# A change to a kernel

A Trainium2 kernel in Tile for eight cores. Each change is traced through the code before it is run; then its result is given, and at the end why.

## The inputs

From the reference program:

~~~python
kernel_name = 'mk_seq_preln_d1_jaxref_r8_8e1583'
~~~

The reference program's inputs, by name, type and shape, before any split over the cores:

~~~text
L0_attn_x: bfloat16 [16, 256, 128]
L0_attn_Wq: bfloat16 [128, 128]
L0_attn_bq: bfloat16 [128]
L0_attn_Wk: bfloat16 [128, 128]
L0_attn_bk: bfloat16 [128]
L0_attn_Wv: bfloat16 [128, 128]
L0_attn_bv: bfloat16 [128]
L0_attn_Wo: bfloat16 [128, 128]
L0_attn_bo: bfloat16 [128]
L0_ffn_Wg: bfloat16 [128, 8]
L0_ffn_Ws1: bfloat16 [128, 256]
L0_ffn_Ws3: bfloat16 [128, 256]
L0_ffn_Ws2: bfloat16 [256, 128]
L0_ffn_We1: bfloat16 [8, 128, 256]
L0_ffn_We3: bfloat16 [8, 128, 256]
L0_ffn_We2: bfloat16 [8, 256, 128]
~~~

## The kernel

This version passes the check below.

~~~python
import numpy as np
from concourse import mybir
BF = mybir.dt.bfloat16
HF = mybir.dt.float16
F32 = mybir.dt.float32
ACT = mybir.ActivationFunctionType
OP = mybir.AluOpType
ET = mybir.EngineType
H, DH, S, D, FF, E = 16, 8, 256, 128, 256, 8
SCALE = 1.0 / float(np.sqrt(DH))
def input_shard_spec():
    return {"L0_attn_x": (("core_a", "core_b", "hbm"), None, None)}
def _constants():
    p = np.arange(128)
    t = np.arange(2)
    pos = (2 * p[None, :] + t[:, None]).reshape(-1).astype(np.float32)
    inv = (1.0 / 10000.0 ** (np.arange(0, DH, 2, dtype=np.float32) / DH)).astype(np.float32)
    pair = (p % 8) // 2
    freq = np.where(pair % 2 == 0, inv[0], inv[2]).astype(np.float32)
    ang = freq[:, None] * pos[None, :]
    sign = np.where(p % 2 == 0, -1.0, 1.0).astype(np.float32)
    mask = np.zeros((128, 4), np.float32)
    mask[p, (p % 32) // 8] = 1.0
    return np.concatenate([np.eye(128, dtype=np.float32), mask, np.cos(ang), np.sin(ang) * sign[:, None]],
                          axis=1).astype(np.float16)
def kernel(tc, ins, outs):
    nc = tc.nc
    V, A, G, T, SP = nc.vector, nc.scalar, nc.gpsimd, nc.tensor, nc.sync
    x = ins["L0_attn_x"]
    out = outs[0]
    cb_d = nc.inline_tensor(_constants(), name="cb_tab")
    with tc.sbuf_pool(name="const", bufs=1) as cp, tc.sbuf_pool(name="work", bufs=2) as wp, \
            tc.psum_pool(name="pM", bufs=2) as pM, tc.psum_pool(name="pA", bufs=1) as pA, \
            tc.manual_schedule(engines={ET.PE, ET.Activation, ET.DVE, ET.Pool, ET.SP}):
        xs = cp.tile([128, 2, 2, 128], BF, name="xs")
        cb = cp.tile([128, 132], HF, name="cb")
        rope = cp.tile([128, 2, 256], HF, name="rope")
        W = {n: cp.tile([128, 128], BF, name="W" + n) for n in "qkvo"}
        brow = cp.tile([128, 4, 128], BF, name="brow")
        Wg = cp.tile([128, 8], BF, name="Wg")
        W1 = cp.tile([128, 9, 256], BF, name="W1")
        W3 = cp.tile([128, 9, 256], BF, name="W3")
        W2 = cp.tile([128, 9, 2, 128], BF, name="W2")
        def ldx(s):
            SP.dma_start(out=xs[:, s], in_=x[s, :, :].rearrange("(p t) d -> p t d", t=2))
        def ldw(n):
            SP.dma_start(out=W[n][:], in_=ins["L0_attn_W" + n][:, :])
        ldx(0)
        SP.dma_start(out=cb[:], in_=cb_d[:, 0:132])
        ldw("k")
        ldw("q")
        SP.dma_start(out=rope[:].rearrange("p a b -> p (a b)"), in_=cb_d[:, 132:644])
        ldw("v")
        ldx(1)
        ident = cb[:, 0:128]
        warm = cp.tile([128, 128], BF, name="warm")
        tiny = cp.tile([128, 4], F32, name="tiny")
        eps = cp.tile([128, 1], F32, name="eps")
        ones = cp.tile([128, 256], HF, name="ones")
        mhalf = cp.tile([128, 2], F32, name="mhalf")
        va = cp.tile([128, 2, 2, 16, 9], HF, name="va")
        mask = cp.tile([128, 4, 256], HF, name="mask")
        Wsw = {n: cp.tile([128, 128], BF, name="Wsw" + n) for n in "kq"}
        bsw = cp.tile([128, 2, 128], BF, name="bsw")
        V.memset(brow[:, 0:2], 0.0)
        V.memset(brow[:, 2:4], 0.0)
        for i, n in enumerate("kq"):
            G.dma_start(out=brow[0:1, i], in_=ins["L0_attn_b" + n][:].unsqueeze(0))
        SP.dma_start(out=brow[0:1, 2], in_=ins["L0_attn_bv"][:].unsqueeze(0))
        ldw("o")
        SP.dma_start(out=brow[0:1, 3], in_=ins["L0_attn_bo"][:].unsqueeze(0))
        SP.dma_start(out=Wg[:], in_=ins["L0_ffn_Wg"][:, :])
        SP.dma_start(out=W1[:, 8], in_=ins["L0_ffn_Ws1"][:, :])
        SP.dma_start(out=W3[:, 8], in_=ins["L0_ffn_Ws3"][:, :])
        SP.dma_start(out=W2[:, 8], in_=ins["L0_ffn_Ws2"][:, :].rearrange("(p c) d -> p c d", c=2))
        for h in range(2):
            es = slice(4 * h, 4 * h + 4)
            SP.dma_start(out=W1[:, es], in_=ins["L0_ffn_We1"][es].rearrange("e d f -> d e f"))
            SP.dma_start(out=W3[:, es], in_=ins["L0_ffn_We3"][es].rearrange("e d f -> d e f"))
            SP.dma_start(out=W2[:, es], in_=ins["L0_ffn_We2"][es].rearrange("e (p c) d -> p e c d", c=2))
        V.memset(warm[:], 0.0)
        V.memset(tiny[:], 1.0)
        V.memset(eps[:], 1e-5)
        V.memset(bsw[:], 0.0)
        V.memset(ones[:], 1.0)
        V.memset(mhalf[:], -0.5)
        V.memset(va[:, :, :, :, 8], 1.0)
        A.activation(tiny[:, 2:3], tiny[:, 0:1], ACT.Sqrt)
        def swap_w(n, eng):
            d2 = Wsw[n][:].rearrange("p (a b) -> p a b", b=2)
            s2 = W[n][:].rearrange("p (a b) -> p a b", b=2)
            for b in range(2):
                eng.tensor_copy(d2[:, :, b], s2[:, :, 1 - b])
        bd = bsw[0:1].rearrange("p i (a b) -> p i a b", b=2)
        bs = brow[0:1, 0:2].rearrange("p i (a b) -> p i a b", b=2)
        for b in range(2):
            G.tensor_copy(bd[:, :, :, b], bs[:, :, :, 1 - b])
        swap_w("k", G)
        G.tensor_copy(mask[:], cb[:, 128:132].unsqueeze(2).to_broadcast([128, 4, 256]))
        def pm(name="pm"):
            return pM.tile([128, 512], F32, name="pm")
        warm4 = warm[:].unsqueeze(1).to_broadcast([128, 4, 128])
        gt = [cp.tile([128, 2, 16], F32, name="gt%d" % s) for s in range(2)]
        rp = [cp.tile([128, 2, 8], F32, name="rp%d" % s) for s in range(2)]
        wps = pm()
        def warmup(n):
            for _ in range(n):
                T.matmul(wps[:], warm[:], warm4, start=True, stop=True)
        warmup(6)
        acc = [pA.tile([128, 512], F32, name="acc%d" % s) for s in range(2)]
        xn = [cp.tile([128, 2, 128], HF, name="xn%d" % s) for s in range(2)]
        xnT = [cp.tile([128, 256], HF, name="xnT%d" % s) for s in range(2)]
        rot = {n: [cp.tile([128, 256], HF, name="rot%s%d" % (n, s)) for s in range(2)] for n in "kq"}
        qm = cp.tile([128, 4, 256], HF, name="qm")
        qz = cp.tile([128, 16, 256], HF, name="qz")
        mv1 = [cp.tile([128, 2, 2], F32, name="mv1%d" % s) for s in range(2)]
        rs1 = [cp.tile([128, 2], F32, name="rs1%d" % s) for s in range(2)]
        def stats1(s):
            mv, rs = mv1[s], rs1[s]
            st = wp.tile([128, 2, 6], F32, name="st1")
            for t in range(2):
                V.bn_stats(st[:, t], xs[:, s, t])
            for t in range(2):
                V.bn_aggr(mv[:, t], st[:, t])
            if s == 0:
                sd = wp.tile([128, 2], F32, name="sd")
                A.activation(sd[:], mv[:, :, 1], ACT.Sqrt, bias=eps[:])
                A.activation(tiny[:, 3:4], tiny[:, 0:1], ACT.Exp)
                V.reciprocal(rs[:], sd[:])
            else:
                ve = wp.tile([128, 2], F32, name="ve")
                V.tensor_scalar(ve[:], mv[:, :, 1], 1e-5, None, OP.add)
                G.tensor_tensor(rs[:], ve[:], mhalf[:], OP.pow)
        def norm1(s):
            for t in range(2):
                V.tensor_scalar(xn[s][:, t], xs[:, s, t], mv1[s][:, t, 0:1], rs1[s][:, t:t + 1], OP.subtract, OP.mult)
        def trans(src, dst, eng=None):
            p = pm()
            pb = p[:].bitcast(HF)
            for t in range(2):
                T.transpose(pb[:, t * 128:(t + 1) * 128], src(t), ident)
            if eng is A:
                A.copy(dst[:], pb[:, 0:256])
            else:
                V.tensor_copy(dst[:], pb[:, 0:256])
        def xT(s):
            trans(lambda t: xn[s][:, t], xnT[s])
        pp = {}
        def proj_b(n, s):
            i = "kq".index(n)
            p = pp[n, s] = pm() if s else acc[1 - i]
            T.matmul(p[:, 0:256], brow[:, i], ones[:], start=True, stop=False, skip_group_check=True)
        def proj_s(n, s):
            T.matmul(pp[n, s][:, 256:512], bsw[:, "kq".index(n)], ones[:], start=False, stop=False,
                     skip_group_check=True)
        def proj_w(n, s):
            p = pp[n, s]
            T.matmul(p[:, 0:256], W[n][:], xnT[s][:], start=False, stop=True, skip_group_check=True)
            T.matmul(p[:, 256:512], Wsw[n][:], xnT[s][:], start=False, stop=True, skip_group_check=True)
        rr = {}
        kc = cp.tile([128, 512], HF, name="kc")
        def ropem(n, s, a, b):
            if (n, s) not in rr:
                rr[n, s] = wp.tile([128, 2, 256], HF, name="r")
            r = rr[n, s]
            pv_ = (kc if (n, s) == ("k", 0) else pp[n, s])[:].rearrange("p (h c) -> p h c", h=2)
            V.tensor_tensor(r[:, :, a:b], pv_[:, :, a:b], rope[:, :, a:b], OP.mult)
        def ropea(n, s, a, b):
            r = rr[n, s]
            V.tensor_tensor(rot[n][s][:, a:b], r[:, 0, a:b], r[:, 1, a:b], OP.add)
        def qmask(jp):
            V.tensor_tensor(qm[:, 2 * jp:2 * jp + 2],
                            rot["q"][0][:].unsqueeze(1).to_broadcast([128, 2, 256]),
                            mask[:, 2 * jp:2 * jp + 2], OP.mult)
        def qgroup(g):
            r = slice(32 * g, 32 * g + 32)
            V.tensor_tensor(qz[r, 4 * g:4 * g + 4], rot["q"][1][r].unsqueeze(1).to_broadcast([32, 4, 256]),
                            mask[r], OP.mult)
        def vproj(s, eng=None):
            p = pm()
            for t in range(2):
                o = p[:, t * 128:(t + 1) * 128]
                T.matmul(o, ones[:, 0:128], brow[:, 2], start=(t == 0), stop=False, skip_group_check=True)
                T.matmul(o, xnT[s][:, t * 128:(t + 1) * 128], W["v"][:], start=False, stop=True,
                         skip_group_check=True)
            (A.copy if eng is A else V.tensor_copy)(
                va[:, s, :, :, 0:8], p[:, 0:256].rearrange("p (t h e) -> p t h e", t=2, h=16))
        oT = [cp.tile([128, 256], HF, name="oT%d" % s) for s in range(2)]
        xn2T = [cp.tile([128, 256], HF, name="xn2T%d" % s) for s in range(2)]
        xw = [cp.tile([128, 9, 256], BF, name="xw%d" % s) for s in range(2)]
        o_ = [cp.tile([128, 2, 16, 8], HF, name="o%d" % s) for s in range(2)]
        xn2 = [cp.tile([128, 2, 128], HF, name="xn2%d" % s) for s in range(2)]
        w = [cp.tile([128, 2, 8], HF, name="w%d" % s) for s in range(2)]
        wT = [cp.tile([16, 128], HF, name="wT%d" % s) for s in range(2)]
        wd = [nc.dram_tensor("wd%d" % s, [16, 128], HF) for s in range(2)]
        wB = [cp.tile([128, 2, 8, 128], HF, name="wB%d" % s) for s in range(2)]
        outsb = cp.tile([128, 2, 2, 128], BF, name="outsb")
        every = [cp.tile([128, 8, n], BF, name="every%d" % i) for i, n in enumerate((256, 128, 128))]
        pv = [acc[s][:, 0:288].rearrange("p (t h e) -> p t h e", t=2, h=16) for s in range(2)]
        st2 = {}
        def resid(p, s, t, first, stop):
            T.matmul(p, ident, xs[:, s, t], start=first, stop=False, skip_group_check=True)
            T.matmul(p, ones[:, 0:128], brow[:, 3], start=False, stop=False, skip_group_check=True)
            T.matmul(p, oT[s][:, t * 128:(t + 1) * 128], W["o"][:], start=False, stop=stop, skip_group_check=True)
        def m_rec(s):
            rc = wp.tile([128, 2, 16], F32, name="rc")
            V.reciprocal(rc[:], pv[s][:, :, :, 8])
            st2["rc", s] = rc
        def m_norm(s):
            rc = st2["rc", s]
            V.tensor_tensor(o_[s][:], pv[s][:, :, :, 0:8], rc[:].unsqueeze(3).to_broadcast([128, 2, 16, 8]),
                            OP.mult)
        def m_oT(s, eng=None):
            trans(lambda t: o_[s][:, t].rearrange("p h e -> p (h e)"), oT[s], eng)
        y_ = {}
        def m_wo(s):
            y_[s] = pA.tile([128, 2, 128], F32, name="acc%d" % s)
            for t in range(2):
                resid(y_[s][:, t], s, t, t == 0, True)
        def m_stats(s):
            p = y_[s][:].rearrange("p t d -> p (t d)")
            mv = wp.tile([128, 2, 2], F32, name="mv2")
            st = wp.tile([128, 2, 6], F32, name="st2")
            for t in range(2):
                V.bn_stats(st[:, t], p[:, t * 128:(t + 1) * 128])
            for t in range(2):
                V.bn_aggr(mv[:, t], st[:, t])
            ve = wp.tile([128, 2], F32, name="ve")
            V.tensor_scalar(ve[:], mv[:, :, 1], 1e-5, None, OP.add)
            rs = wp.tile([128, 2], F32, name="rs2")
            G.tensor_tensor(rs[:], ve[:], mhalf[:], OP.pow)
            st2["mv", s] = (mv, rs)
        def m_xn2(s):
            p = y_[s][:].rearrange("p t d -> p (t d)")
            mv, rs = st2["mv", s]
            if s == 1:
                nm = wp.tile([128, 2], F32, name="nm")
                V.scalar_tensor_tensor(nm[:], mv[:, :, 0], -1.0, rs[:], OP.mult, OP.mult)
                for t in range(2):
                    A.activation(xn2[s][:, t], p[:, t * 128:(t + 1) * 128], ACT.Identity, bias=nm[:, t:t + 1],
                                 scale=rs[:, t:t + 1])
                return
            for t in range(2):
                V.tensor_scalar(xn2[s][:, t], p[:, t * 128:(t + 1) * 128], mv[:, t, 0:1], rs[:, t:t + 1],
                                OP.subtract, OP.mult)
        def m_x2T(s, eng=None):
            trans(lambda t: xn2[s][:, t], xn2T[s], eng)
            V.tensor_scalar(xw[s][:, 8], xn2T[s][:], 1.0 / 3.0, None, OP.mult)
        def m_gate(s):
            pg = pm()
            for t in range(2):
                T.matmul(pg[:, t * 8:(t + 1) * 8], xn2T[s][:, t * 128:(t + 1) * 128], Wg[:],
                         start=(t == 0), stop=True, skip_group_check=True)
            st2["g", s] = pg
        def m_top2(s):
            pg = st2["g", s]
            g8 = gt[s][:, :, 0:8]
            if s == 0:
                eg = wp.tile([128, 16], F32, name="eg")
                A.activation(eg[:], pg[:, 0:16], ACT.Exp, scale=-1.0)
                e1 = wp.tile([128, 16], F32, name="e1")
                V.tensor_scalar(e1[:], eg[:], 1.0, None, OP.add)
                V.reciprocal(g8, e1[:].rearrange("p (t e) -> p t e", t=2))
            else:
                z0 = wp.tile([128, 16], F32, name="z0")
                V.tensor_scalar(z0[:], pg[:, 0:16], 1e-20, None, OP.is_lt)
                z = wp.tile([128, 16], F32, name="eg")
                V.scalar_tensor_tensor(z[:], pg[:, 0:16], -1e-20, z0[:], OP.is_gt, OP.mult)
                x1 = wp.tile([128, 16], F32, name="e1")
                V.scalar_tensor_tensor(x1[:], z[:], 2e-20, pg[:, 0:16], OP.mult, OP.add)
                sg = wp.tile([128, 16], F32, name="sg")
                A.activation(sg[:], x1[:], ACT.Silu)
                rx = wp.tile([128, 16], F32, name="rx")
                V.reciprocal(rx[:], x1[:])
                V.tensor_tensor(g8, sg[:].rearrange("p (t e) -> p t e", t=2),
                                rx[:].rearrange("p (t e) -> p t e", t=2), OP.mult)
            m8 = wp.tile([128, 2, 8], F32, name="m8")
            for t in range(2):
                V.max(m8[:, t], gt[s][:, t, 0:8])
            V.tensor_copy(rp[s][:, :, 0:2], m8[:, :, 0:2])
            den = wp.tile([128, 2], F32, name="den")
            V.tensor_tensor(den[:], m8[:, :, 0], m8[:, :, 1], OP.add)
            rep = wp.tile([128, 2, 16], F32, name="rep")
            for t in range(2):
                V.match_replace(rep[:, t], rp[s][:, t], gt[s][:, t], 0.0)
            d3 = wp.tile([128, 2], F32, name="d3")
            V.tensor_scalar(d3[:], den[:], 3.0, None, OP.mult)
            df = wp.tile([128, 2, 8], F32, name="df")
            V.tensor_tensor(df[:], g8, rep[:, :, 0:8], OP.subtract)
            rd = wp.tile([128, 2], F32, name="rd")
            V.reciprocal(rd[:], d3[:])
            V.tensor_tensor(w[s][:], df[:], rd[:].unsqueeze(2).to_broadcast([128, 2, 8]), OP.mult)
        def m_wT(s):
            p = pm()
            pb = p[:].bitcast(HF)
            T.transpose(pb[0:16, 0:128], w[s][:].rearrange("p t e -> p (t e)"), ident)
            A.copy(wT[s][:], pb[0:16, 0:128])
            SP.dma_start(out=wd[s][:, :], in_=wT[s][:])
            SP.dma_start(out=wB[s][:].rearrange("p t e n -> p (t e n)"),
                         in_=wd[s][:, :].flatten().unsqueeze(0).to_broadcast([128, 2048]))
        def x_pool(s, e0, e1, eng):
            for t in range(2):
                eng.tensor_tensor(xw[s][:, e0:e1, t * 128:(t + 1) * 128], wB[s][:, t, e0:e1],
                                  xn2T[s][:, t * 128:(t + 1) * 128].unsqueeze(1).to_broadcast([128, e1 - e0, 128]),
                                  OP.mult)
        def m_xw(s, ep):
            pw = pM.tile([128, 2, 256], F32, name="pm")
            for ei in range(2):
                for t in range(2):
                    e = 2 * ep + ei
                    T.matmul(pw[:, ei, t * 128:(t + 1) * 128], w[s][:, t, e:e + 1].to_broadcast([128, 128]),
                             ident, start=True, stop=True, skip_group_check=True)
            V.tensor_tensor(xw[s][:, 2 * ep:2 * ep + 2], pw[:],
                            xn2T[s][:].unsqueeze(1).to_broadcast([128, 2, 256]), OP.mult)
        stats1(0)
        norm1(0)
        proj_b("k", 0)
        proj_b("q", 0)
        xT(0)
        swap_w("q", V)
        stats1(1)
        G.memset(qz[:], 0.0)
        for s in range(2):
            for i in range(8):
                G.memset(gt[s][:, :, 8 + i:9 + i], -1.0 - i)
                if i < 6:
                    G.memset(rp[s][:, :, 2 + i:3 + i], -1.0 - i)
        proj_s("k", 0)
        proj_s("q", 0)
        warmup(1)
        proj_w("k", 0)
        proj_w("q", 0)
        A.copy(kc[:], pp["k", 0][:])
        ropem("q", 0, 0, 256)
        ropem("k", 0, 0, 128)
        ropea("q", 0, 0, 256)
        ropea("k", 0, 0, 128)
        qmask(0)
        ropem("k", 0, 128, 256)
        ropea("k", 0, 128, 256)
        qmask(1)
        norm1(1)
        vproj(0, A)
        warmup(5)
        units = [(0, kt, [(4 * g + 2 * jp + j) for g in (2 * gp, 2 * gp + 1) for j in range(2)])
                 for jp in range(2) for kt in range(2) for gp in range(2)]
        units += [(1, kt, list(range(4 * g, 4 * g + 4))) for g in range(4) for kt in range(2)]
        with tc.psum_pool(name="pS", bufs=2) as pS:
            ps_ = {}
            pe_ = {}
            def score(i):
                s, kt, hs = units[i]
                ps = pS.tile([128, 4, 256], F32, name="ps")
                ks = slice(kt * 128, (kt + 1) * 128)
                for a in range(2):
                    h = hs[2 * a]
                    if s == 0:
                        r = slice(32 * (h // 4), 32 * (h // 4) + 32)
                        T.matmul(ps[:, 2 * a:2 * a + 2], rot["k"][0][r, ks], qm[r, h % 4:h % 4 + 2],
                                 start=True, stop=True, tile_position=(r.start, 0))
                    else:
                        T.matmul(ps[:, 2 * a:2 * a + 2], rot["k"][1][:, ks], qz[:, h:h + 2], start=True, stop=True)
                ps_[i] = ps
            def expo(i):
                pe = wp.tile([128, 4, 256], BF, name="pe", bufs=3)
                A.activation(pe[:], ps_[i][:], ACT.Exp, scale=SCALE)
                pe_[i] = pe
            def pvmm(i):
                s, kt, hs = units[i]
                for a, h in enumerate(hs):
                    for qt in range(2):
                        T.matmul(pv[s][:, qt, h], pe_[i][:, a, qt * 128:(qt + 1) * 128],
                                 va[:, s, kt, h], start=(i % 8 == 0 and a + qt == 0),
                                 stop=(kt == 1), skip_group_check=True)
            def filler(i, n=3):
                s = units[i][0]
                for _ in range(n):
                    T.matmul(acc[s][:, 288:512].rearrange("p (a b) -> p a b", b=112), warm[:],
                             warm[:, 0:112].unsqueeze(1).to_broadcast([128, 2, 112]),
                             start=False, stop=True, skip_group_check=True)
            def F(i, n=2):
                return lambda: filler(i, n)
            pre = {0: [lambda: warmup(2)], 1: [lambda: warmup(2)]}
            extra = {
                0: [lambda: xT(1)],
                1: [lambda: proj_b("k", 1), lambda: proj_s("k", 1), lambda: proj_w("k", 1),
                    lambda: ropem("k", 1, 0, 256), lambda: ropea("k", 1, 0, 256)],
                2: [lambda: proj_b("q", 1), lambda: proj_s("q", 1), lambda: proj_w("q", 1),
                    lambda: ropem("q", 1, 0, 256), lambda: ropea("q", 1, 0, 256), lambda: qgroup(0)],
                3: [lambda: vproj(1), lambda: qgroup(1)],
                4: [F(3), lambda: qgroup(2)],
                5: [F(4), lambda: qgroup(3)],
                6: [F(5)],
                7: [F(6)],
                8: [lambda: m_rec(0), lambda: m_norm(0), lambda: m_oT(0)],
                9: [lambda: m_wo(0), lambda: m_stats(0)],
                11: [lambda: m_xn2(0)],
                12: [lambda: m_x2T(0)],
                13: [lambda: m_gate(0)],
                14: [lambda: m_top2(0)],
                15: [lambda: m_wT(0), lambda: m_xw(0, 0)],
            }
            score(0)
            score(1)
            for i in range(16):
                expo(i)
                for f in pre.get(i, ()):
                    f()
                if i + 2 < 16:
                    score(i + 2)
                if i > 0:
                    pvmm(i - 1)
                for f in extra.get(i, ()):
                    f()
            pvmm(15)
        A.activation(tiny[:, 2:3], tiny[:, 0:1], ACT.Silu)
        order = [(0, 0, 256, (e,)) for e in (8, 0, 1, 2, 3, 4, 5, 6, 7)]
        order += [(1, 0, 256, (8,))]
        for t in range(2):
            order += [(1, t * 128, 128, es) for es in ((0, 1), (2, 3), (4, 5), (6, 7))]
        NU = len(order)
        h1_, h3_, h_ = {}, {}, {}
        with tc.psum_pool(name="pH", bufs=2) as pH:
            def fill(i, Wt, src, name):
                s, n0, nt, es = order[i]
                p = pH.tile([128, 512], F32, name=name)
                v = p[:, 0:len(es) * 2 * nt].rearrange("p (e c n) -> p e c n", e=len(es), c=2)
                for ei, e in enumerate(es):
                    for c in range(2):
                        T.matmul(v[:, ei, c], Wt[:, e].rearrange("p (m c) -> p c m", c=2)[:, c],
                                 src(s, e)[:, n0:n0 + nt], start=True, stop=True, skip_group_check=True)
                return p
            def fill1(i):
                h1_[i] = fill(i, W1, lambda s, e: xn2T[s], "h1")
            def fill3(i):
                h3_[i] = fill(i, W3, lambda s, e: xw[s][:, e], "h3")
            def act(i):
                s, n0, nt, es = order[i]
                n = len(es) * 2 * nt
                sl = wp.tile([128, 512], BF, name="sl", bufs=3)
                A.activation(sl[:, 0:n], h1_[i][:, 0:n], ACT.Silu)
                h = wp.tile([128, 512], BF, name="h", bufs=3)
                V.tensor_tensor(h[:, 0:n], h3_[i][:, 0:n], sl[:, 0:n], OP.mult)
                h_[i] = h[:, 0:n].rearrange("p (e c n) -> p e c n", e=len(es), c=2)
            def ymm(i):
                s, n0, nt, es = order[i]
                for t in range(nt // 128):
                    tt = n0 // 128 + t
                    for ei, e in enumerate(es):
                        for c in range(2):
                            T.matmul(y_[s][:, tt], h_[i][:, ei, c, t * 128:(t + 1) * 128], W2[:, e, c],
                                     start=False, stop=(e == 7 and c == 1), skip_group_check=True)
            def send(k):
                s, t0, nt = ((0, 0, 2), (1, 0, 1), (1, 1, 1))[k]
                V.tensor_copy(outsb[:, s, t0:t0 + nt], y_[s][:, t0:t0 + nt])
                with tc.collective(replica_groups=[list(range(8))], shared_outs=[every[k][:]], sems=1) as cc:
                    (recv,) = cc.sems
                    inc = cc.remote_dma_broadcast_einops(
                        every[k][:], outsb[:, s, t0:t0 + nt].rearrange("p t d -> p (t d)"), remote_sem=recv,
                        repeat="R p f -> S p R f")
                    cc.wait_inc(recv, inc, acquire=[every[k][:]])
                o = out[:, :, :].rearrange("(r s) (p t) d -> s p r t d", s=2, t=2)[s]
                SP.dma_start(out=o[:, :, t0:t0 + nt], in_=every[k][:].rearrange("p r (t d) -> p r t d", t=nt))
            extra2 = {
                0: [lambda: m_oT(1, A)],
                1: [lambda: m_xw(0, 1), lambda: m_wo(1), lambda: m_stats(1)],
                3: [lambda: x_pool(0, 4, 6, G), lambda: m_xn2(1)],
                4: [lambda: m_x2T(1, A), lambda: x_pool(0, 6, 8, G)],
                5: [lambda: m_gate(1), lambda: m_top2(1)],
                7: [lambda: m_xw(1, 0)],
                8: [lambda: m_xw(1, 1)],
                9: [lambda: m_xw(1, 2), lambda: send(0)],
                10: [lambda: m_xw(1, 3)],
                14: [lambda: send(1)],
            }
            m_rec(1)
            m_norm(1)
            fill1(0)
            fill3(0)
            for i in range(NU):
                act(i)
                if i + 1 < NU:
                    fill1(i + 1)
                    fill3(i + 1)
                if i > 0:
                    ymm(i - 1)
                for f in extra2.get(i, ()):
                    f()
            ymm(NU - 1)
            send(2)
~~~

## The check

Each version is built for the chip and then run in the instruction-level simulator with its race detector on. The run must end, and the outputs must be finite and agree with the reference within bounds. A version can fail by a data race, a semaphore race, a deadlock, NaN or inf, wrong values, a read of memory that it has not written, or a refusal by the build. The simulator fills memory that was never written with NaN and refuses most reads of bytes that still belong to an earlier tile. Tile gives a tile its slot at its first write; tiles of one tag take their slots in the order in which the code first writes them, while other ready work may be reordered; a deadlock over slots is found when the kernel is built.

## Change 1, to the kernel above

~~~diff
--- before.py
+++ after.py
@@ -111,8 +111,8 @@
         xn = [cp.tile([128, 2, 128], HF, name="xn%d" % s) for s in range(2)]
         xnT = [cp.tile([128, 256], HF, name="xnT%d" % s) for s in range(2)]
         rot = {n: [cp.tile([128, 256], HF, name="rot%s%d" % (n, s)) for s in range(2)] for n in "kq"}
-        qm = cp.tile([128, 4, 256], HF, name="qm")
-        qz = cp.tile([128, 16, 256], HF, name="qz")
+        qz = [cp.tile([128, 16, 256], HF, name="qz%d" % s) for s in range(2)]
+        V.memset(qz[0][:, 0:4], 0.0)
         mv1 = [cp.tile([128, 2, 2], F32, name="mv1%d" % s) for s in range(2)]
         rs1 = [cp.tile([128, 2], F32, name="rs1%d" % s) for s in range(2)]
         def stats1(s):
@@ -146,42 +146,61 @@
         def xT(s):
             trans(lambda t: xn[s][:, t], xnT[s])
         pp = {}
-        def proj_b(n, s):
+        def proj_b(n):
             i = "kq".index(n)
-            p = pp[n, s] = pm() if s else acc[1 - i]
+            p = pp[n, 0] = acc[1 - i]
             T.matmul(p[:, 0:256], brow[:, i], ones[:], start=True, stop=False, skip_group_check=True)
-        def proj_s(n, s):
-            T.matmul(pp[n, s][:, 256:512], bsw[:, "kq".index(n)], ones[:], start=False, stop=False,
+        def proj_s(n):
+            T.matmul(pp[n, 0][:, 256:512], bsw[:, "kq".index(n)], ones[:], start=False, stop=False,
                      skip_group_check=True)
         def proj_w(n, s):
+            if s:
+                pp[n, s] = pm()
             p = pp[n, s]
-            T.matmul(p[:, 0:256], W[n][:], xnT[s][:], start=False, stop=True, skip_group_check=True)
+            T.matmul(p[:, 0:256], W[n][:], xnT[s][:], start=bool(s), stop=True, skip_group_check=True)
             T.matmul(p[:, 256:512], Wsw[n][:], xnT[s][:], start=False, stop=True, skip_group_check=True)
+        bcol = cp.tile([128, 4], F32, name="bcol")
+        bvc = cp.tile([128, 1], BF, name="bvc")
+        bo2 = cp.tile([128, 128], HF, name="bo2")
+        G.memset(bo2[:], 0.0)
+        def bias_cols():
+            p = pm()
+            rows = [brow[:, 0], bsw[:, 0], brow[:, 1], bsw[:, 1], brow[:, 2]]
+            for j, r in enumerate(rows):
+                T.matmul(p[:, j:j + 1], r, ones[:, 0:1], start=(j == 0), stop=True, skip_group_check=True)
+            V.tensor_copy(bcol[:], p[:, 0:4])
+            V.tensor_copy(bvc[:], p[:, 4:5])
+        def bias_out():
+            p = pm()
+            T.matmul(p[0:1, 0:128], bvc[:], W["o"][:], start=True, stop=False, skip_group_check=True)
+            T.matmul(p[0:1, 0:128], ones[:, 0:1], brow[:, 3], start=False, stop=True, skip_group_check=True)
+            V.tensor_copy(bo2[0:1], p[0:1, 0:128])
         rr = {}
         kc = cp.tile([128, 512], HF, name="kc")
         def ropem(n, s, a, b):
             if (n, s) not in rr:
                 rr[n, s] = wp.tile([128, 2, 256], HF, name="r")
             r = rr[n, s]
-            pv_ = (kc if (n, s) == ("k", 0) else pp[n, s])[:].rearrange("p (h c) -> p h c", h=2)
+            if s:
+                for h in range(2):
+                    V.scalar_tensor_tensor(r[:, h, a:b], pp[n, s][:, 256 * h + a:256 * h + b],
+                                           bcol[:, 2 * "kq".index(n) + h:2 * "kq".index(n) + h + 1],
+                                           rope[:, h, a:b], OP.add, OP.mult)
+                return
+            pv_ = (kc if n == "k" else pp[n, s])[:].rearrange("p (h c) -> p h c", h=2)
             V.tensor_tensor(r[:, :, a:b], pv_[:, :, a:b], rope[:, :, a:b], OP.mult)
         def ropea(n, s, a, b):
             r = rr[n, s]
             V.tensor_tensor(rot[n][s][:, a:b], r[:, 0, a:b], r[:, 1, a:b], OP.add)
-        def qmask(jp):
-            V.tensor_tensor(qm[:, 2 * jp:2 * jp + 2],
-                            rot["q"][0][:].unsqueeze(1).to_broadcast([128, 2, 256]),
-                            mask[:, 2 * jp:2 * jp + 2], OP.mult)
-        def qgroup(g):
+        def qgroup(s, g, a=0, n=4, eng=None):
             r = slice(32 * g, 32 * g + 32)
-            V.tensor_tensor(qz[r, 4 * g:4 * g + 4], rot["q"][1][r].unsqueeze(1).to_broadcast([32, 4, 256]),
-                            mask[r], OP.mult)
+            (eng or V).tensor_tensor(qz[s][r, 4 * g + a:4 * g + a + n],
+                                     rot["q"][s][r].unsqueeze(1).to_broadcast([32, n, 256]), mask[r, a:a + n], OP.mult)
         def vproj(s, eng=None):
             p = pm()
             for t in range(2):
                 o = p[:, t * 128:(t + 1) * 128]
-                T.matmul(o, ones[:, 0:128], brow[:, 2], start=(t == 0), stop=False, skip_group_check=True)
-                T.matmul(o, xnT[s][:, t * 128:(t + 1) * 128], W["v"][:], start=False, stop=True,
+                T.matmul(o, xnT[s][:, t * 128:(t + 1) * 128], W["v"][:], start=(t == 0), stop=True,
                          skip_group_check=True)
             (A.copy if eng is A else V.tensor_copy)(
                 va[:, s, :, :, 0:8], p[:, 0:256].rearrange("p (t h e) -> p t h e", t=2, h=16))
@@ -200,7 +219,7 @@
         st2 = {}
         def resid(p, s, t, first, stop):
             T.matmul(p, ident, xs[:, s, t], start=first, stop=False, skip_group_check=True)
-            T.matmul(p, ones[:, 0:128], brow[:, 3], start=False, stop=False, skip_group_check=True)
+            T.matmul(p, ones[:, 0:128], bo2[:], start=False, stop=False, skip_group_check=True)
             T.matmul(p, oT[s][:, t * 128:(t + 1) * 128], W["o"][:], start=False, stop=stop, skip_group_check=True)
         def m_rec(s):
             rc = wp.tile([128, 2, 16], F32, name="rc")
@@ -253,6 +272,10 @@
                          start=(t == 0), stop=True, skip_group_check=True)
             st2["g", s] = pg
         def m_top2(s):
+            m_top2a(s)
+            m_top2b(s)
+            m_top2c(s)
+        def m_top2a(s):
             pg = st2["g", s]
             g8 = gt[s][:, :, 0:8]
             if s == 0:
@@ -270,6 +293,11 @@
                 V.scalar_tensor_tensor(x1[:], z[:], 2e-20, pg[:, 0:16], OP.mult, OP.add)
                 sg = wp.tile([128, 16], F32, name="sg")
                 A.activation(sg[:], x1[:], ACT.Silu)
+                st2["x", s] = (sg, x1)
+        def m_top2b(s):
+            g8 = gt[s][:, :, 0:8]
+            if s == 1:
+                sg, x1 = st2["x", s]
                 rx = wp.tile([128, 16], F32, name="rx")
                 V.reciprocal(rx[:], x1[:])
                 V.tensor_tensor(g8, sg[:].rearrange("p (t e) -> p t e", t=2),
@@ -277,6 +305,10 @@
             m8 = wp.tile([128, 2, 8], F32, name="m8")
             for t in range(2):
                 V.max(m8[:, t], gt[s][:, t, 0:8])
+            st2["m", s] = m8
+        def m_top2c(s):
+            g8 = gt[s][:, :, 0:8]
+            m8 = st2["m", s]
             V.tensor_copy(rp[s][:, :, 0:2], m8[:, :, 0:2])
             den = wp.tile([128, 2], F32, name="den")
             V.tensor_tensor(den[:], m8[:, :, 0], m8[:, :, 1], OP.add)
@@ -294,7 +326,7 @@
             p = pm()
             pb = p[:].bitcast(HF)
             T.transpose(pb[0:16, 0:128], w[s][:].rearrange("p t e -> p (t e)"), ident)
-            A.copy(wT[s][:], pb[0:16, 0:128])
+            V.tensor_copy(wT[s][:], pb[0:16, 0:128])
             SP.dma_start(out=wd[s][:, :], in_=wT[s][:])
             SP.dma_start(out=wB[s][:].rearrange("p t e n -> p (t e n)"),
                          in_=wd[s][:, :].flatten().unsqueeze(0).to_broadcast([128, 2048]))
@@ -314,19 +346,22 @@
                             xn2T[s][:].unsqueeze(1).to_broadcast([128, 2, 256]), OP.mult)
         stats1(0)
         norm1(0)
-        proj_b("k", 0)
-        proj_b("q", 0)
+        proj_b("k")
+        proj_b("q")
         xT(0)
         swap_w("q", V)
         stats1(1)
-        G.memset(qz[:], 0.0)
+        for g in range(1, 4):
+            G.memset(qz[0][:, 4 * g:4 * g + 4], 0.0)
+        for g in range(4):
+            G.memset(qz[1][:, 4 * g:4 * g + 4], 0.0)
         for s in range(2):
             for i in range(8):
                 G.memset(gt[s][:, :, 8 + i:9 + i], -1.0 - i)
                 if i < 6:
                     G.memset(rp[s][:, :, 2 + i:3 + i], -1.0 - i)
-        proj_s("k", 0)
-        proj_s("q", 0)
+        proj_s("k")
+        proj_s("q")
         warmup(1)
         proj_w("k", 0)
         proj_w("q", 0)
@@ -335,16 +370,15 @@
         ropem("k", 0, 0, 128)
         ropea("q", 0, 0, 256)
         ropea("k", 0, 0, 128)
-        qmask(0)
+        qgroup(0, 0, 0, 2)
+        qgroup(0, 0, 2, 2)
         ropem("k", 0, 128, 256)
         ropea("k", 0, 128, 256)
-        qmask(1)
+        qgroup(0, 1)
         norm1(1)
         vproj(0, A)
         warmup(5)
-        units = [(0, kt, [(4 * g + 2 * jp + j) for g in (2 * gp, 2 * gp + 1) for j in range(2)])
-                 for jp in range(2) for kt in range(2) for gp in range(2)]
-        units += [(1, kt, list(range(4 * g, 4 * g + 4))) for g in range(4) for kt in range(2)]
+        units = [(s, kt, list(range(4 * g, 4 * g + 4))) for s in range(2) for g in range(4) for kt in range(2)]
         with tc.psum_pool(name="pS", bufs=2) as pS:
             ps_ = {}
             pe_ = {}
@@ -354,16 +388,13 @@
                 ks = slice(kt * 128, (kt + 1) * 128)
                 for a in range(2):
                     h = hs[2 * a]
-                    if s == 0:
-                        r = slice(32 * (h // 4), 32 * (h // 4) + 32)
-                        T.matmul(ps[:, 2 * a:2 * a + 2], rot["k"][0][r, ks], qm[r, h % 4:h % 4 + 2],
-                                 start=True, stop=True, tile_position=(r.start, 0))
-                    else:
-                        T.matmul(ps[:, 2 * a:2 * a + 2], rot["k"][1][:, ks], qz[:, h:h + 2], start=True, stop=True)
+                    T.matmul(ps[:, 2 * a:2 * a + 2], rot["k"][s][:, ks], qz[s][:, h:h + 2], start=True, stop=True)
                 ps_[i] = ps
             def expo(i):
                 pe = wp.tile([128, 4, 256], BF, name="pe", bufs=3)
-                A.activation(pe[:], ps_[i][:], ACT.Exp, scale=SCALE)
+                for a in (0, 2) if i == 0 else (0,):
+                    b = a + 2 if i == 0 else 4
+                    A.activation(pe[:, a:b], ps_[i][:, a:b], ACT.Exp, scale=SCALE)
                 pe_[i] = pe
             def pvmm(i):
                 s, kt, hs = units[i]
@@ -372,33 +403,22 @@
                         T.matmul(pv[s][:, qt, h], pe_[i][:, a, qt * 128:(qt + 1) * 128],
                                  va[:, s, kt, h], start=(i % 8 == 0 and a + qt == 0),
                                  stop=(kt == 1), skip_group_check=True)
-            def filler(i, n=3):
-                s = units[i][0]
-                for _ in range(n):
-                    T.matmul(acc[s][:, 288:512].rearrange("p (a b) -> p a b", b=112), warm[:],
-                             warm[:, 0:112].unsqueeze(1).to_broadcast([128, 2, 112]),
-                             start=False, stop=True, skip_group_check=True)
-            def F(i, n=2):
-                return lambda: filler(i, n)
-            pre = {0: [lambda: warmup(2)], 1: [lambda: warmup(2)]}
+            pre = {0: [lambda: warmup(1)], 1: [lambda: warmup(1)]}
             extra = {
-                0: [lambda: xT(1)],
-                1: [lambda: proj_b("k", 1), lambda: proj_s("k", 1), lambda: proj_w("k", 1),
-                    lambda: ropem("k", 1, 0, 256), lambda: ropea("k", 1, 0, 256)],
-                2: [lambda: proj_b("q", 1), lambda: proj_s("q", 1), lambda: proj_w("q", 1),
-                    lambda: ropem("q", 1, 0, 256), lambda: ropea("q", 1, 0, 256), lambda: qgroup(0)],
-                3: [lambda: vproj(1), lambda: qgroup(1)],
-                4: [F(3), lambda: qgroup(2)],
-                5: [F(4), lambda: qgroup(3)],
-                6: [F(5)],
-                7: [F(6)],
-                8: [lambda: m_rec(0), lambda: m_norm(0), lambda: m_oT(0)],
-                9: [lambda: m_wo(0), lambda: m_stats(0)],
+                0: [lambda: xT(1), bias_cols],
+                1: [lambda: proj_w("k", 1), lambda: qgroup(0, 2), lambda: ropem("k", 1, 0, 256),
+                    lambda: ropea("k", 1, 0, 256)],
+                2: [lambda: proj_w("q", 1), lambda: ropem("q", 1, 0, 256), lambda: qgroup(0, 3),
+                    lambda: ropea("q", 1, 0, 256)],
+                3: [lambda: vproj(1), lambda: qgroup(1, 0), lambda: qgroup(1, 2, eng=G)],
+                4: [bias_out, lambda: qgroup(1, 1)],
+                8: [lambda: m_rec(0), lambda: m_norm(0)],
+                9: [lambda: m_oT(0), lambda: qgroup(1, 3)],
+                10: [lambda: m_wo(0), lambda: m_stats(0)],
                 11: [lambda: m_xn2(0)],
                 12: [lambda: m_x2T(0)],
                 13: [lambda: m_gate(0)],
                 14: [lambda: m_top2(0)],
-                15: [lambda: m_wT(0), lambda: m_xw(0, 0)],
             }
             score(0)
             score(1)
@@ -440,7 +460,11 @@
                 sl = wp.tile([128, 512], BF, name="sl", bufs=3)
                 A.activation(sl[:, 0:n], h1_[i][:, 0:n], ACT.Silu)
                 h = wp.tile([128, 512], BF, name="h", bufs=3)
-                V.tensor_tensor(h[:, 0:n], h3_[i][:, 0:n], sl[:, 0:n], OP.mult)
+                src = h3_[i]
+                if i in (3, 5, 7, 10, 12, 14):
+                    src = wp.tile([128, 512], BF, name="h3c")
+                    A.copy(src[:, 0:n], h3_[i][:, 0:n])
+                V.tensor_tensor(h[:, 0:n], src[:, 0:n], sl[:, 0:n], OP.mult)
                 h_[i] = h[:, 0:n].rearrange("p (e c n) -> p e c n", e=len(es), c=2)
             def ymm(i):
                 s, n0, nt, es = order[i]
@@ -452,7 +476,7 @@
                                      start=False, stop=(e == 7 and c == 1), skip_group_check=True)
             def send(k):
                 s, t0, nt = ((0, 0, 2), (1, 0, 1), (1, 1, 1))[k]
-                V.tensor_copy(outsb[:, s, t0:t0 + nt], y_[s][:, t0:t0 + nt])
+                A.copy(outsb[:, s, t0:t0 + nt], y_[s][:, t0:t0 + nt])
                 with tc.collective(replica_groups=[list(range(8))], shared_outs=[every[k][:]], sems=1) as cc:
                     (recv,) = cc.sems
                     inc = cc.remote_dma_broadcast_einops(
@@ -461,30 +485,41 @@
                     cc.wait_inc(recv, inc, acquire=[every[k][:]])
                 o = out[:, :, :].rearrange("(r s) (p t) d -> s p r t d", s=2, t=2)[s]
                 SP.dma_start(out=o[:, :, t0:t0 + nt], in_=every[k][:].rearrange("p r (t d) -> p r t d", t=nt))
-            extra2 = {
-                0: [lambda: m_oT(1, A)],
-                1: [lambda: m_xw(0, 1), lambda: m_wo(1), lambda: m_stats(1)],
-                3: [lambda: x_pool(0, 4, 6, G), lambda: m_xn2(1)],
-                4: [lambda: m_x2T(1, A), lambda: x_pool(0, 6, 8, G)],
-                5: [lambda: m_gate(1), lambda: m_top2(1)],
+            ha = {
+                2: [lambda: m_xn2(1)],
+                5: [lambda: m_top2b(1)],
+                6: [lambda: m_top2c(1)],
+            }
+            hb = {
+                0: [lambda: m_xw(0, 1), lambda: m_stats(1), lambda: m_wT(0)],
+                3: [lambda: m_x2T(1, A)],
+                4: [lambda: m_gate(1), lambda: m_top2a(1), lambda: x_pool(0, 4, 6, G), lambda: x_pool(0, 6, 8, G)],
                 7: [lambda: m_xw(1, 0)],
                 8: [lambda: m_xw(1, 1)],
                 9: [lambda: m_xw(1, 2), lambda: send(0)],
                 10: [lambda: m_xw(1, 3)],
                 14: [lambda: send(1)],
             }
+            fill1(0)
+            fill3(0)
+            fill1(1)
             m_rec(1)
             m_norm(1)
-            fill1(0)
-            fill3(0)
+            m_xw(0, 0)
+            m_oT(1, A)
+            fill3(1)
+            m_wo(1)
             for i in range(NU):
                 act(i)
-                if i + 1 < NU:
-                    fill1(i + 1)
-                    fill3(i + 1)
+                for f in ha.get(i, ()):
+                    f()
                 if i > 0:
                     ymm(i - 1)
-                for f in extra2.get(i, ()):
+                if i + 2 < NU:
+                    fill1(i + 2)
+                for f in hb.get(i, ()):
                     f()
+                if i + 2 < NU:
+                    fill3(i + 2)
             ymm(NU - 1)
             send(2)
~~~

### Trace

1. The hunks in order.
 - `qm` goes. `qz` becomes two tiles `[128,16,256]` HF, and DVE clears `qz[0][:,0:4]`.
 - `proj_b`/`proj_s` lose `s`. `proj_w` allocates `pm` for `s=1` and sets `start=bool(s)`.
 - New `bias_cols`, `bias_out`, `bcol`, `bvc` and `bo2`. `ropem` for `s=1` adds `bcol`. `vproj` loses its bias matmul, and `resid` reads `bo2`.
 - `qgroup(s,g,a,n,eng)` replaces `qmask`.
 - `m_top2` is split in three. The `wT` copy moves to DVE.
 - Pool clears the rest of both `qz` tiles in slices.
 - `units` becomes group-major for both `s`. `score` has one form, `expo(0)` is split in two, and `filler` is gone.
 - `extra` is rescheduled.
 - `act` copies `h3` through `h3c` for six indices. `send` copies on ACT.
 - `extra2` becomes `ha`/`hb`. The prologue fills two ahead, and the loop runs `fill1(i+2)`, `hb`, `fill3(i+2)`.

2. `qz` coverage. DVE clears heads 0–3 of `qz[0]`, Pool clears 4–15 (g = 1, 2, 3), and Pool clears all 16 heads of `qz[1]`. `qgroup(0,0,0,2)` writes `qz[0][0:32,0:2]` from `mask[0:32,0:2]`, and the next call writes heads 2–3. All operands start on the same partition. Does any score read a head before its group is built?
 - Scores 0 and 1 need g0, and scores 2 and 3 need g1; both are built before the loop.
 - `score(4)` is issued at i=2 and g2 is built at i=1. `score(6)` is issued at i=4 and g3 is built at i=2.
 - `score(8)` is issued at i=6, with `qgroup(1,0)` at i=3. `score(10)` is issued at i=8, with `qgroup(1,1)` at i=4. `score(12)` is issued at i=10, with `qgroup(1,2,eng=G)` at i=3. `score(14)` is issued at i=12, with `qgroup(1,3)` at i=9.
 Every head is written before it is scored. Pool touches only SBUF here.

3. Biases. `bias_cols` writes five one-column matmuls into one bank; only j=0 has `start`. The Trainium skill's PSUM page says such a start clears the written-bits of the whole bank on the written quadrants, so columns 1–4 are overwritten, not added to stale data. The columns are bk, swapped bk, bq, swapped bq, bv, and `ropem` indexes `2*i+h`, which matches. `scalar_tensor_tensor` has one PSUM tensor input (`pp`), while `rope` and `bcol` are in SBUF. `proj_w(n,1)` starts columns 0:256, which clears the bits of 256:512 too; the second matmul overwrites.

4. Is dropping the V bias before attention still right? Softmax weights sum to one through the ninth column of `va`, so bv adds to the normalised output. `bias_out` forms bv·Wo + bo in row 0. `bo2` has its other rows zeroed by `G.memset(bo2[:], 0.0)`. It is built at i=4 and first read by `m_wo(0)` at i=10. The algebra holds.

5. Accumulators under the new unit order. For i=0, unit (0, kt 0, heads 0–3) starts acc0 once. Each later head meets clear bits at kt=0 and accumulates at kt=1. Unit 8 does the same on acc1. `m_rec(0)` at i=8 follows `pvmm(7)` in the code. `m_wo(0)` at i=10 reallocates tag `acc0` after `m_norm(0)`, the last reader of the old tile.

6. `pm` slots. `wps` holds one slot until `pre[1]`; in the meantime `xT`, `vproj(0)` and `bias_cols` take the other slot, each with its reader following at once. Then `proj_w("k",1)` and `proj_w("q",1)` are followed by their `ropem` calls. `pg` of i=13 is read at i=14 with no other `pm` request between. No wait cycle shows.

7. `pH` depth. Tags `h1` and `h3` have two slots each. The prologue fills indices 0 and 1, and `fill1(2)` and `fill3(2)` follow `act(0)`, which reads both tiles of index 0. The pattern holds up to i=12 and `fill3(14)`. `h3c` is fully written over 0:n before it is multiplied.

8. Expert inputs for `fill3`. The printed order is `for e in (8, 0, 1, 2, 3, 4, 5, 6, 7)`, so index 5 is e=4, 6 is e=5, 7 is e=6 and 8 is e=7. `fill3` reads `xw[s][:, e]`. The look-ahead is now two. Does each slice have its writer before it?
 - `fill3(0)`, e=8: `m_x2T(0)` at i=12 of the first loop.
 - `fill3(1)` and `fill3(2)`, e=0 and 1: `m_xw(0,0)` in the prologue.
 - `fill3(3)` at i=1 and `fill3(4)` at i=2, e=2 and 3: `m_xw(0,1)` in `hb[0]`.
 - `fill3(5)` at i=3, e=4: the writer is `x_pool(0, 4, 6, G)`, and it sits in `hb[4]`.

9. The order at i=3 is `act(3)`, no `ha` entry, `ymm(2)`, `fill1(5)`, `hb[3]` = `m_x2T(1, A)`, then `fill3(5)`. In SBUF `m_x2T(1)` writes only `xn2T[1]` and `xw[1][:,8]`. At i=4 `m_gate(1)`, `m_top2a(1)` and both `x_pool` calls follow. So the matmul over `xw[0][:,4]` is traced before the Pool write of that slice. In the earlier code `x_pool(0,4,6,G)` ran in `extra2[3]` and `fill3(5)` was issued at i=4, which was the right order.

10. Could dependency tracking put the Pool write first? Dependencies follow traced accesses: a read before a write is a write-after-read, so the Pool multiply waits for the matmul. Could another line fill the slice? The calls for s=0 are `m_xw(0,0)`, `m_xw(0,1)`, column 8 and the two `x_pool` calls; none covers experts 4–5 earlier. `xw0` is a `bufs=1` constant tile with its own tag, and no memset touches it. The bytes are unwritten when `fill3(5)` streams them.

11. The remaining `fill3` calls. `fill3(6)`, at i=4 after `hb[4]`, finds e=5 written, and indices 7 and 8 find e=6 and 7. For s=1, `fill3(10)` at i=8 needs experts 0 and 1 from `m_xw(1,0)` in `hb[7]`; indices 11, 12 and 13 follow `hb[8]`, `hb[9]` and `hb[10]`. Those close.

12. Forecast. One fault stands: `fill3(5)` reads `xw[0][:,4]` before anything writes it, on every schedule that respects the traced order. The simulator's fill would make the product NaN and carry it into `y_[0]`, but the unwritten read comes first, so that is the expected failure, with NaN as its other possible report.

Verdict before the run: it reads memory that it has not written, or goes out of bounds (chance of passing: 3 in 100).

### Result

The version read memory that it had not written, or went out of bounds.

~~~text
concourse.bass_interp.WorkerFailure: Worker process crashed during simulation: 1 (exit code 1), 2 (exit code 1), 3 (exit code 1), 4 (exit code 1), 5 (exit code 1), 6 (exit code 1), 7 (exit code 1), 8 (exit code 1)
Worker 1 raised RuntimeError: Attempt to read data for sbuf tensor xw0_204 (id: 54) accessed memory that's uninitialized
(The other workers' errors are in this exception's `raised`, and on stderr.)
~~~

## Trying a fix

Steps 8 and 9 found it: the message's `xw0` is `xw[0]`, whose slice `[:, 4]` `fill3(5)` reads at i=3. `x_pool(0, 4, 6, G)` must precede that fill, so it belongs in `hb[3]`. The `fill3` order shows no second such slip.

~~~diff
--- before.py
+++ after.py
@@ -493,6 +493,6 @@
             hb = {
                 0: [lambda: m_xw(0, 1), lambda: m_stats(1), lambda: m_wT(0)],
-                3: [lambda: m_x2T(1, A)],
-                4: [lambda: m_gate(1), lambda: m_top2a(1), lambda: x_pool(0, 4, 6, G), lambda: x_pool(0, 6, 8, G)],
+                3: [lambda: m_x2T(1, A), lambda: x_pool(0, 4, 6, G)],
+                4: [lambda: m_gate(1), lambda: m_top2a(1), lambda: x_pool(0, 6, 8, G)],
                 7: [lambda: m_xw(1, 0)],
                 8: [lambda: m_xw(1, 1)],
~~~

`hb[3]` runs before `fill3(5)`, so experts 4 and 5 are written first; experts 6 and 7 still come from `hb[4]`, before `fill3(7)`. `wB[0]` comes from `m_wT(0)` in `hb[0]`, so the Pool wait depends on no later matmul and closes no cycle. No tile is added. The remaining risk is a fault in the later sends or second-half code that the early stop hid. Chance of passing: 88 in 100.

The patched version passed the check.

The run confirms that the check passes with `x_pool(0, 4, 6, G)` in `hb[3]`; the patched version was not run on a chip. The patch cures the fault: the slice now has its writer before its reader in code order. It gives up only the call's later place in `hb[4]`; the look-ahead of two stays. By the code's order `hb[1]` or `hb[2]` would serve as well, since both follow `m_wT(0)`.

## Why change 1 failed

Dependencies follow the traced order, so a write traced after a read can only wait for it and never feed it. Before the change, `x_pool(0, 4, 6, G)` stood in `extra2[3]` and `fill3(5)` came on trip 4. In the new loop, which runs `hb` before `fill3`, it took both the longer look-ahead and the move to key 4 to make the fault: with key 3, or with `fill3(5)` still on trip 4, the write would come first.

A chip would be harmed too: by the code's own order, expert 4 would be multiplied from whatever bytes the tile held.

The trace in hindsight. Steps 8 to 10 decided it, and they hold. The message confirms the tile and the kind of fault; it does not print the slice.

Step 7 is false in "The pattern holds up to i=12 and `fill3(14)`". `order` has 1 + 8 + 1 + 8 = 18 entries, so the guard `i + 2 < NU` admits trips up to i=15, and the last call is `fill3(17)`. The slot argument is unchanged, and the patched version ran through all of these trips.

That NaN would otherwise reach `y_[0]`, as step 12 says, is not run.

To carry over. When a software-pipelined loop's look-ahead grows, or producer calls move between its hooks, list for each look-ahead read the trip that issues it and the trip that writes its slice, and where the two are the same trip, check which comes first within it.
